# A change to a kernel

A Trainium2 kernel in raw Bass. Each change is traced through the code before it is run; then its result is given, and at the end why.

## The inputs

From the reference program:

~~~python
kernel_name = 'mk_flamingo_gated_d1_seqx_r4_ac5af8'
~~~

The reference program's inputs, by name, type and shape:

~~~text
x: float32 [32, 128, 256]
ctx_1024: float32 [32, 128, 256]
mask_BxS2_bk1: bool [32, 128]
g_xattn: float32 [1]
g_ffn: float32 [1]
L0_xattn_Wq: float32 [256, 256]
L0_xattn_bq: float32 [256]
L0_xattn_Wk: float32 [256, 256]
L0_xattn_bk: float32 [256]
L0_xattn_Wv: float32 [256, 256]
L0_xattn_bv: float32 [256]
L0_xattn_Wo: float32 [256, 256]
L0_xattn_bo: float32 [256]
L0_ffn_fast_b: float32 [16, 16]
L0_ffn_w_fc: float32 [1024, 256]
L0_ffn_w_proj: float32 [256, 1024]
L0_ffn_u: float32 [1024, 16]
L0_ffn_v: float32 [16, 256]
L0_ffn_gate: float32 []
~~~

## The kernel

This version passes the check below. Parts that the changes do not touch are left out, as marked.

~~~python
from contextlib import ExitStack
import concourse.bass as bass
from concourse import mybir
F32 = mybir.dt.float32
F32R = mybir.dt.float32r
BF16 = mybir.dt.bfloat16
ALU = mybir.AluOpType
ACT = mybir.ActivationFunctionType
AX_X = mybir.AxisListType.X
P = 128
SEQS, SEQ, D = 32, 128, 256
HEADS = 16
DEPTH = D // HEADS
HID = 1024
RANK = 16
SG = 4
GROUPS = SEQS // SG
TOK = SG * SEQ
DC = D // P
HC = HID // P
QUARTERS = HEADS // 4
STEPS = SG * QUARTERS
STRIP = 32
PROB_BUFFERS = 3
MIX_LAG = 2
LAST_TAIL = (("Turn4", 0), ("Norm4", 0), ("Turn2", 1), ("Turn2Low", 2), ("Out", 3), ("OutSum", 3))
STATS2_AT, NORM2_AT, TURN3_AT, LOW_RANK_AT = 3, 5, (6, 7), 8
LOAD_AT, BIAS_AT = 7, 14
X_CTX_AT, X_STATS_AT, X_NORM_AT = 5, 11, 14
UP_AT = (9, 10, 11, 12, 13, 14, 15, 16)
UP_LAG = 1
X_TURN_AT = (16, 17)
X_PROJ_AT = (3, 5, 7, 9)
X_VAL_AT = (11, 13, 15)
STACK0_AT = 13
DOWN_AT = (2, 3, 5, 8, 11, 13, 15, 17)
TAIL_LAGS = (("Evict", 0), ("Turn4", 1), ("Norm4", 1), ("Turn2", 2), ("Turn2Low", 3), ("Out", 4), ("OutSum", 4))
EXP_STEPS = STEPS + MIX_LAG
MAX_SLOTS = 5
EPS = 1e-5
SCALE_MIN = 1e-5
MASKED = 1e30
K_PARTS = [0, 0, 1, 1, 0, 2]
Q_PARTS = [0, 1, 0, 1, 2, 0]
ROWS_QK = DEPTH * len(K_PARTS)
ROW_MASK = ROWS_QK
ROW_MAX = ROWS_QK + 1
ROWS_S1 = ROWS_QK + 1
ROWS_S2 = ROWS_QK + 4
def schedule(first, last):
    at = [[] for _ in range(STEPS + EXP_STEPS)]
    def put(slot, distance, name, *arg):
        if not (first and distance < 0 or last and distance > 0):
            at[slot].append((distance, name, *arg))
    for name, slot in LAST_TAIL:
        put(slot, -1, name, SG - 1)
    put(0, 0, "XVal", SG - 1)
    put(1, 0, "XValSum", SG - 1)
    for name, slot in (("Stats2", STATS2_AT), ("Norm2", NORM2_AT), ("Keep", NORM2_AT)):
        put(slot, -1, name)
    for half, slot in enumerate(TURN3_AT):
        put(slot, -1, "Turn3", half)
        put(slot + 1, -1, "Turn3Low", half)
    put(LOW_RANK_AT, -1, "LowRank")
    put(LOW_RANK_AT + 1, -1, "LowRankLow")
    put(LOAD_AT, 0, "Load")
    put(0, 1, "XLoad")
    put(X_CTX_AT, 1, "XCtx")
    put(X_STATS_AT, 1, "XStats")
    put(X_NORM_AT, 1, "XNorm")
    put(STEPS // 2, 0, "Shift", 0)
    put(STEPS // 2 + 1, 0, "ShiftTurn", 0)
    put(STEPS - 1, 0, "Shift", 1)
    put(BIAS_AT, 0, "Bias")
    if first:
        put(STEPS - 1, 0, "Prepare")
    put(STEPS + 1, 0, "ShiftTurn", 1)
    for u, slot in enumerate(UP_AT):
        put(slot, -1, "Up", u)
        put(slot + UP_LAG, -1, "UpLow", u)
    for half, slot in enumerate(X_TURN_AT):
        put(slot, 1, "XTurn", half)
        put(slot + 1, 1, "XTurnLow", half)
    for m, slot in enumerate(X_PROJ_AT):
        put(STEPS + slot, 1, "XProj", m)
        put(STEPS + slot + 1, 1, "XParts", m)
    for b, slot in enumerate(X_VAL_AT):
        put(STEPS + slot, 1, "XVal", b)
        put(STEPS + slot + 1, 1, "XValSum", b)
    for b in range(SG - 1):
        for name, lag in TAIL_LAGS:
            put(STEPS + QUARTERS * (b + 1) + MIX_LAG - 1 + lag, 0, name, b)
    put(STEPS + QUARTERS * SG + MIX_LAG - 1, 0, "Evict", SG - 1)
    for n, slot in enumerate(DOWN_AT):
        put(STEPS + slot, -1, "Down", n)
        if n % 2 == 1:
            put(min(STEPS + slot + 1, len(at) - 1), -1, "Gain", n // 2)
    put(STEPS + STACK0_AT, 1, "XStack", 0)
    put(len(at) - 1, -1, "Store")
    put(len(at) - 1, 1, "XStack", 1)
    steps = []
    for s in range(len(at)):
        if s < STEPS:
            steps.append((0, "Max", s))
        elif s < 2 * STEPS:
            steps.append((0, "Exp", s - STEPS))
        if 0 <= s - STEPS - MIX_LAG < STEPS:
            steps.append((0, "Mix", s - STEPS - MIX_LAG))
        steps += at[s]
    return steps
def stages_x0():
    turns = [step for half in range(2) for step in (("XTurn", half), ("XTurnLow", half))]
    projections = [[("XProj", m), ("XParts", m)] for m in range(2 * DC)]
    values = [step for b in range(SG - 1) for step in (("XVal", b), ("XValSum", b))]
    return [("XStats",), ("XNorm",), ("Weights", 0), *turns, ("XCtx",), *projections[0], *projections[1],
            ("Weights", 1), *projections[2], *projections[3], *values, ("XStack", 0), ("XStack", 1), ("LoadF",)]
def stages_last():
    ups = [step for u in range(HC) for step in (("Up", u), ("UpLow", u))]
    downs = [step for b in range(SG) for step in (("Down", 2 * b), ("Down", 2 * b + 1), ("Gain", b))]
    return [("Turn4", SG - 1), ("Norm4", SG - 1), ("Turn2", SG - 1), ("Turn2Low", SG - 1), ("Out", SG - 1), ("OutSum", SG - 1),
            ("Stats2",), ("Norm2",), ("Keep",), ("Turn3", 0), ("Turn3", 1), ("Turn3Low", 0), ("Turn3Low", 1), ("LowRank",),
            ("LowRankLow",), *ups, *downs, ("Store",)]
def walk(engine, stages):
    def turn(g, first=False, last=False):
        for distance, name, *arg in schedule(first, last):
            if name in stages:
                stages[name](g + distance, *arg)
    for name, *arg in stages_x0():
        if name in stages:
            stages[name](0, *arg)
    turn(0, first=True)
    with engine.Fori(1, GROUPS - 1) as g:
        turn(g)
    turn(GROUPS - 1, last=True)
    for name, *arg in stages_last():
        if name in stages:
            stages[name](GROUPS - 1, *arg)
def need(engine, sem, count):
    if isinstance(count, int) and count <= 0:
        return
    engine.wait_ge(sem, count)
def build_block(nc, x, ctx_t, mask, g_xattn, g_ffn, wq, bq, wk, bk, wv, bv, wo, bo,
                fast_b_t, w_fc_t, w_proj_t, u_t8, v, gate, out):
    with ExitStack() as stack:
        def sb(name, shape, dt):
            return stack.enter_context(nc.sbuf_tensor(name, shape, dt))
        def psum(name, shape):
            return stack.enter_context(nc.psum_tensor(name, shape, F32))
        def sem(name):
            return stack.enter_context(nc.semaphore(name))
# ... lines 151 to 160 left out
        gates = sb("gates", [P, 4], F32)
# ... lines 162 to 167 left out
        v_in = sb("v_in", [RANK, D], F32)
        fb_in = sb("fb_in", [RANK, RANK], F32)
        fv = sb("fv", [P, DC, RANK], F32)
        fv_hi = sb("fv_hi", [P, DC, RANK], F32R)
        fv_rows = sb("fv_rows", [P, DC, P // RANK, RANK], F32R)
        u_rows = sb("u_rows", [P, HID], F32R)
# ... lines 174 to 190 left out
        qk = sb("qk", [P, 2, TOK], F32)
        rest = sb("rest", [P, TOK], F32)
        parts = sb("parts", [P, 2 * DC, 3, TOK], BF16)
        vals = sb("vals", [P, SG, HEADS, STRIP], F32)
        q_stack = sb("q_stack", [P, HEADS, TOK], BF16)
        k_stack = sb("k_stack", [P, HEADS, TOK], BF16)
# ... lines 197 to 214 left out
        with ExitStack() as early:
            def early_sb(name, shape):
                return early.enter_context(nc.sbuf_tensor(name, shape, F32))
            fc_in = early_sb("fc_in", [P, DC, HID])
            pj_in = early_sb("pj_in", [P, HC, D])
            fc_abs = early_sb("fc_abs", [P, DC, HID])
            pj_abs = early_sb("pj_abs", [P, HC, D])
            half_scale = early_sb("half_scale", [P, 2, HID])
            scale_row = early_sb("scale_row", [P, HID])
            u_in = early_sb("u_in", [P, HID])
# ... lines 225 to 233 left out
        scratch_qk = nc.dram_tensor("scratch_qk", (2, 3, D, TOK), BF16, kind="Internal").ap()
        scratch_max = nc.dram_tensor("scratch_max", (3, HEADS, TOK), BF16, kind="Internal").ap()
        scratch_mask = nc.dram_tensor("scratch_mask", (GROUPS, TOK), BF16, kind="Internal").ap()
        w_loaded = [sem("wq_wk_loaded"), sem("wv_wo_loaded")]
        fc_loaded = sem("fc_loaded")
        small_loaded = sem("small_loaded")
        low_loaded = sem("low_loaded")
# ... lines 241 to 243 left out
        consts_made = sem("consts_made")
        pool_consts = sem("pool_consts")
# ... lines 246 to 252 left out
        sums_read = sem("sums_read")
        over_half = sem("over_half")
        scales_made = sem("scales_made")
        tern_made = sem("tern_made")
        low_made = sem("low_made")
# ... lines 258 to 262 left out
        x_var_made = sem("x_var_made")
        x_rstd_made = sem("x_rstd_made")
# ... lines 265 to 271 left out
        qk_biased = sem("qk_biased")
        part_high = sem("part_high")
        part_rest = sem("part_rest")
        part_low = sem("part_low")
        parts_written = [sem(f"parts_written{m}") for m in range(2 * DC)]
        k_stacked = [sem(f"k_stacked{half}") for half in range(2)]
        q_stacked = [sem(f"q_stacked{half}") for half in range(2)]
# ... lines 279 to 324 left out
        SMALL_LOADS, LOW_LOADS, POOL_CONSTS, STACK_CONSTS = 8, 3, 6, 3
        stack_k_loads = len(K_PARTS) + 1
        stack_q_loads = len(Q_PARTS)
        FV_COL = D + HC
        block = stack.enter_context(nc.Block())
        @block.sync
        def _(sp):
# ... lines 332 to 337 left out
            def load(g):
                need(sp, x1_kept, g)
                if isinstance(g, int) and g == 0:
                    sp.wait_ge(w_split, 2)
                sp.dma_start(x1[:, :, :], x[bass.ds(SG * g, SG)].rearrange("b p d -> p b d")).then_inc(res_loaded, 16)
            def shift(g, half):
                cols = slice(half * TOK // 2, (half + 1) * TOK // 2)
                sp.wait_ge(max_rows_made, 2 * g + half + 1)
                sp.dma_start(scratch_max.rearrange("n h t -> (n h) t")[:, cols], max_rows[:, cols]
                             ).then_inc(max_written[half], 16)
                sp.wait_ge(max_written[half], 16 * (g + 1))
                sp.dma_start(q_stack[ROW_MAX:ROW_MAX + 3, :, cols], scratch_max[:, :, cols]
                             ).then_inc(max_loaded[half], 16)
            def x_proj(g, m):
                sp.wait_ge(part_low, 2 * DC * g + m + 1)
                sp.dma_start(scratch_qk[m // DC].rearrange("n (c p) t -> c p n t", p=P)[m % DC],
                             parts[:, m, :, :]).then_inc(parts_written[m], 16)
            def x_stack(g, half):
                cols = slice(half * TOK // 2, (half + 1) * TOK // 2)
                need(sp, s2_done, STEPS * (g - 1) + (half + 1) * STEPS // 2)
                for which, names, tile, done in ((0, Q_PARTS, q_stack, q_stacked), (1, K_PARTS, k_stack, k_stacked)):
                    if half == 0:
                        for c in range(DC):
                            sp.wait_ge(parts_written[DC * which + c], 16 * (g + 1))
                    for n, part in enumerate(names):
                        sp.dma_start(tile[DEPTH * n:DEPTH * (n + 1), :, cols],
                                     scratch_qk[which, part, :, cols].rearrange("(h d) t -> d h t", d=DEPTH)
                                     ).then_inc(done[half], 16)
                row = scratch_mask[bass.ds(g, 1), cols]
                sp.dma_start(k_stack[ROW_MASK:ROW_MASK + 1, :, cols],
                             row.unsqueeze(1).to_broadcast([1, HEADS, TOK // 2])).then_inc(k_stacked[half], 16)
            def store(g):
                sp.wait_ge(out_made, SG * (g + 1))
                sp.dma_start(out[bass.ds(SG * g, SG)].rearrange("b p d -> p b d"), kept[:, :, :]).then_inc(stored, 16)
            def load_weights(half):
                for n in (2 * half, 2 * half + 1):
                    sp.dma_start(w_in[:, n, :, :], (wq, wk, wv, wo)[n].rearrange("(c p) n -> p c n", p=P)
                                 ).then_inc(w_loaded[half], 16)
            def load_ffn(g):
                sp.dma_start(fc_in[:, :, :], w_fc_t.rearrange("(c p) n -> p c n", p=P)).then_inc(fc_loaded, 16)
                sp.dma_start(pj_in[:, :, :], w_proj_t.rearrange("(c p) n -> p c n", p=P)).then_inc(fc_loaded, 16)
                sp.dma_start(v_in[:, :], v).then_inc(low_loaded, 16)
                sp.dma_start(fb_in[:, :], fast_b_t).then_inc(low_loaded, 16)
                sp.dma_start(u_in[:, :], u_t8).then_inc(low_loaded, 16)
            sp.dma_start(x_in[:, :, :], x[0:SG].rearrange("b p d -> p b d")).then_inc(x_loaded, 16)
            load_weights(0)
            for n, b in enumerate((bq, bk)):
                sp.dma_start(bias_qk[:, n, :], b).then_inc(small_loaded, 16)
            for n, s in enumerate((g_xattn, g_ffn, gate)):
                sp.dma_start(gates[:, n:n + 1], s.partition_broadcast(P)).then_inc(small_loaded, 16)
            for tile, b in ((bias_v, bv), (bias_o, bo)):
                sp.dma_start(tile[:, :], b.partition_broadcast(P)).then_inc(small_loaded, 16)
            sp.dma_start(mask_in[:, :], mask.rearrange("(g s) k -> g (s k)", s=SG)).then_inc(small_loaded, 16)
            sp.dma_start(c_in[:, :, :], ctx_t[:, 0:TOK].rearrange("(c p) t -> p c t", p=P)).then_inc(c_loaded, 16)
            load_weights(1)
            sp.wait_ge(mask_made, 1)
            sp.dma_start(scratch_mask, mask_row[:, :]).then_inc(mask_written, 16)
            sp.wait_ge(consts_made, STACK_CONSTS)
            sp.wait_ge(mask_written, 16)
            walk(sp, {"XLoad": x_load, "Load": load, "ShiftTurn": shift, "XParts": x_proj, "XStack": x_stack,
                      "LoadF": load_ffn, "Store": store})
            sp.wait_ge(stored, 16 * GROUPS)
        @block.tensor
        def _(pe):
            def split_product(dst, pairs):
                for n, (lhs, rhs) in enumerate(pairs):
                    mm = pe.matmul(dst, lhs, rhs, start=n == 0, stop=n == len(pairs) - 1)
                return mm
            def prepare(g):
                pe.wait_ge(low_loaded, 16 * LOW_LOADS)
                for c in range(DC):
                    pe.matmul(bank_mix[:, FV_COL + c * RANK:FV_COL + (c + 1) * RANK], v_in[:, c * P:(c + 1) * P],
                                   fb_in[:, :], start=True, stop=True)
                pe.wait_ge(abs_made, 2)
                pe.wait_ge(consts_made, STACK_CONSTS)
                for n in range(2):
                    split_product(bank_f[:, n, :], [(ones[:, :], fc_abs[:, c, n * 512:(n + 1) * 512]) for c in range(DC)])
                split_product(bank_mix[:, 0:D], [(ones[:, :], pj_abs[:, c, :]) for c in range(HC)])
                for u in range(HC):
                    mm = split_product(bank_mix[:, D + u:D + u + 1],
                                       [(fc_abs[:, c, u * P:(u + 1) * P], ones[:, 0:1]) for c in range(DC)])
                mm.then_inc(sums_made, 1)
# ... lines 420 to 430 left out
            def x_proj(g, m):
                which, c = m // DC, m % DC
                hi, lo = (xt_hi, xt_lo) if which == 0 else (ct_hi, ct_lo)
                if m == 0:
                    pe.wait_ge(xt_lo_made, 2 * g + 2)
                    need(pe, w_split, 1)
                else:
                    pe.wait_ge(qk_biased, 2 * DC * g + m)
                if m == DC:
                    pe.wait_ge(ct_hi_made, g + 1)
                    pe.wait_ge(ct_lo_made, g + 1)
                cols = slice(c * P, (c + 1) * P)
                split_product(bank_x[:, :], [(w[:, which, k, cols], t[:, k, :])
                                             for w, t in ((w_hi, hi), (w_lo, hi), (w_hi, lo)) for k in range(DC)]
                              ).then_inc(qk_projected, 1)
# ... lines 446 to 471 left out
            def shift(g, half):
                pe.wait_ge(max_split, 2 * g + half + 1)
                if half == 0:
                    need(pe, nt_lo_made, 2 * g)
                else:
                    pe.wait_ge(max_rows_made, 2 * g + 1)
                rows = bank_t[0:MAX_SLOTS * HEADS, 0, 0:TOK // 2].bitcast(BF16)
                for b in range(2 * half, 2 * half + 2):
                    mm = pe.transpose(rows[:, b * SEQ:(b + 1) * SEQ],
                                      max_parts[:, b, :, :].rearrange("p n h -> p (n h)"), ident16[:, :])
                mm.then_inc(max_turned, 1)
# ... lines 483 to 526 left out
            def out_proj(g, b):
                pe.wait_ge(at_lo_made, SG * g + b + 1)
                split_product(bank_t[:, 0, 0:D], [(t[:, k, :], w[:, 3, k, :])
                                                  for w, t in ((w_hi, at_hi), (w_lo, at_hi), (w_hi, at_lo)) for k in range(DC)]
                              ).then_inc(o_projected, 1)
# ... lines 532 to 539 left out
            def low_rank(g):
                pe.wait_ge(nt_lo_made, 2 * (g + 1))
                need(pe, low_made, 2)
                split_product(bank_f[:, 0, :], [(fv_rows[:, k, :, :].rearrange("p a r -> p (a r)"), t[:, k, :])
                                                for t in (nt_hi, nt_lo) for k in range(DC)]).then_inc(low_summed, 1)
# ... lines 545 to 581 left out
        def _(act):
# ... lines 583 to 591 left out
            def prepare(g):
                act.wait_ge(fc_loaded, 32)
                for w, w_abs in ((fc_in, fc_abs), (pj_in, pj_abs)):
                    act.activation(w_abs[:, :, :], w[:, :, :], ACT.Abs).then_inc(abs_made, 1)
                act.wait_ge(abs_made, 2)
                for w in (fc_in, pj_in):
                    act.activation(w[:, :, :], w[:, :, :], ACT.Sign).then_inc(signs_made, 1)
            def x_turn(g, half):
                act.wait_ge(x_turned, 2 * g + half + 1)
                need(act, qk_projected, 2 * DC * g)
                act.activation(xt_hi[:, :, 2 * half * SEQ:2 * (half + 1) * SEQ],
                               bank_x[:, :].rearrange("p (c t) -> p c t", c=DC), ACT.Copy).then_inc(xt_hi_made, 1)
            def x_ctx(g):
                act.wait_ge(c_loaded, 16 * (g + 1))
                need(act, v_projected, SG * g)
                act.activation(ct_hi[:, :, :], c_in[:, :, :], ACT.Copy).then_inc(ct_hi_made, 1)
            def x_proj(g, m):
                act.wait_ge(qk_projected, 2 * DC * g + m + 1)
                need(act, part_rest, 2 * DC * g + m - 1)
                act.activation(qk[:, m % 2, :], bank_x[:, :], ACT.Identity,
                               bias=bias_qk[:, m // DC, m % DC:m % DC + 1]).then_inc(qk_biased, 1)
            def shift(g, half):
                cols = slice(half * TOK // 2, (half + 1) * TOK // 2)
                act.wait_ge(max_turned, 2 * g + half + 1)
                need(act, max_written[half], 16 * g)
                act.activation(max_rows[:, cols], bank_t[0:3 * HEADS, 0, 0:TOK // 2].bitcast(BF16)[:, cols], ACT.Copy
                               ).then_inc(max_rows_made, 1)
            def exp_scores(g, s):
                act.wait_ge(s2_done, STEPS * g + s + 1)
                need(act, mix_done, STEPS * g + max(0, s + 1 - PROB_BUFFERS))
                act.activation(probs[:, s % PROB_BUFFERS, :, :].rearrange("p n t -> p (n t)"), bank_score[:, s % 2, :], ACT.Exp,
                               scale=float(DEPTH) ** -0.5).then_inc(exp_done, 1)
            def turn2(g, b):
                act.wait_ge(attn_turned, SG * g + b + 1)
                need(act, o_projected, SG * g + b)
                act.activation(at_hi[:, :, :], bank_t[:, 1, 0:D].rearrange("p (c t) -> p c t", c=DC), ACT.Copy
                               ).then_inc(at_hi_made, 1)
# ... lines 629 to 639 left out
            def low_rank(g):
                act.wait_ge(low_summed, g + 1)
                act.activation(low_rows[:, :], bank_f[:, 0, :], ACT.Copy).then_inc(low_hi_made, 1)
            def up(g, u):
                act.wait_ge(up_done, HC * g + u + 1)
                if u >= 2:
                    act.wait_ge(square_made, HC * g + u - 1)
                act.activation(relu[:, u % 2, :], bank_f[:, (u + 1) % 2, :], ACT.Relu, scale=fc_scale[:, u:u + 1]
                               ).then_inc(relu_made, 1)
                act.wait_ge(relu_made, HC * g + u + 1)
                act.activation(sq_hi[:, u, :], relu[:, u % 2, :], ACT.Square).then_inc(sq_hi_made, 1)
            walk(act, {"Weights": weights, "Prepare": prepare, "XTurn": x_turn, "XCtx": x_ctx, "XProj": x_proj, "ShiftTurn": shift, "Exp": exp_scores, "Turn2": turn2,
                       "Keep": keep, "Turn3": turn3, "LowRank": low_rank, "Up": up})
        @block.vector
        def _(dve):
            def weights(g, half):
                pair = slice(2 * half, 2 * half + 2)
                if half == 0:
# ... lines 658 to 668 left out
            def prepare(g):
                dve.wait_ge(sums_made, 1)
                dve.tensor_scalar(scale_row[:, :], bank_f[:, :, :].rearrange("p a n -> p (a n)"), 1.0 / D, SCALE_MIN,
                                  ALU.mult, ALU.max).then_inc(scales_made, 1)
                dve.tensor_scalar(fc_scale[:, :], bank_mix[:, D:D + HC], 1.0 / D, SCALE_MIN, ALU.mult, ALU.max
                                  ).then_inc(scales_made, 1)
                dve.tensor_scalar(pj_scale[:, :], bank_mix[:, 0:D], 1.0 / HID, SCALE_MIN, ALU.mult, ALU.max
                                  ).then_inc(sums_read, 1)
                dve.wait_ge(scales_made, 2)
                dve.wait_ge(sums_read, 1)
                dve.tensor_scalar(half_scale[:, 0, :], scale_row[:, :], 0.5, None, ALU.mult).then_inc(scales_made, 1)
                dve.tensor_scalar(pj_half[:, :], pj_scale[:, :], 0.5, None, ALU.mult).then_inc(scales_made, 1)
                dve.tensor_scalar(pj_gain[:, :], pj_scale[:, :], gates[:, 1:2], None, ALU.mult).then_inc(scales_made, 1)
                dve.tensor_copy(fv[:, :, :], bank_mix[:, FV_COL:FV_COL + DC * RANK].rearrange("p (c r) -> p c r", c=DC)
                                ).then_inc(sums_read, 1)
                dve.wait_ge(scales_made, 5)
                for c in range(DC):
                    last = dve.tensor_tensor(fc_abs[:, c, :], fc_abs[:, c, :], half_scale[:, 0, :], ALU.is_gt)
                last.then_inc(over_half, 1)
                last = dve.tensor_tensor(pj_abs[:, :, :], pj_abs[:, :, :],
                                         pj_half[:, :].unsqueeze(1).to_broadcast([P, HC, D]), ALU.is_gt)
                last.then_inc(over_half, 1)
                dve.reciprocal(half_scale[:, 1, :], scale_row[:, :]).then_inc(scales_made, 1)
                dve.tensor_scalar(u_in[:, :], u_in[:, :], gates[:, 2:3], None, ALU.mult).then_inc(scales_made, 1)
                dve.wait_ge(sums_read, 2)
                dve.tensor_copy(fv_hi[:, :, :], fv[:, :, :]).then_inc(scales_made, 1)
                dve.wait_ge(scales_made, 8)
                dve.tensor_tensor(u_in[:, :], u_in[:, :], half_scale[:, 1, :], ALU.mult).then_inc(scales_made, 1)
                for a in range(0, P // RANK, 2):
                    dve.tensor_copy(fv_rows[:, :, a, :], fv_hi[:, :, :].bitcast(F32))
                    dve.tensor_tensor(fv_rows[:, :, a + 1, :], fv[:, :, :], fv_hi[:, :, :].bitcast(F32), ALU.subtract)
                dve.wait_ge(scales_made, 9)
                dve.tensor_copy(u_rows[:, :], u_in[:, :]).then_inc(low_made, 1)
                dve.wait_ge(low_made, 1)
                for q in (1, 3):
                    rows = slice(32 * q, 32 * (q + 1))
                    last = dve.tensor_tensor(u_rows[rows, :], u_in[rows, :], u_rows[rows, :].bitcast(F32), ALU.subtract)
                last.then_inc(low_made, 1)
            def x_stats(g):
                dve.wait_ge(x_loaded, 16 * (g + 1))
                need(dve, x_rstd_made, g)
                for b in range(SG):
                    last = dve.bn_stats(x_stat[:, b, :], x_in[:, b, :])
                last.then_inc(x_counted, 1)
                dve.wait_ge(x_counted, g + 1)
                dve.memset(hold[:, :], 0.0)
                for b in range(SG):
                    last = dve.bn_aggr(x_mean[:, b, :], x_stat[:, b, :])
                last.then_inc(x_averaged, 1)
# ... lines 718 to 727 left out
            def x_proj(g, m):
                dve.wait_ge(qk_biased, 2 * DC * g + m + 1)
                need(dve, parts_written[m], 16 * g)
                dve.tensor_copy(parts[:, m, 0, :], qk[:, m % 2, :]).then_inc(part_high, 1)
# ... lines 732 to 745 left out
            def shift(g, half):
                bs = slice(2 * half, 2 * half + 2)
                done = 2 * g + half + 1
                dve.wait_ge(max_taken, STEPS * g + (half + 1) * STEPS // 2)
                need(dve, max_turned, 2 * g)
                dve.tensor_scalar(max_parts[:, bs, 0, :], maxima[:, bs, :], -1.0, None, ALU.mult).then_inc(max_high, 1)
                dve.wait_ge(max_high, done)
                dve.scalar_tensor_tensor(max_rest[:, bs, :], maxima[:, bs, :], -1.0, max_parts[:, bs, 0, :], ALU.mult,
                                         ALU.subtract).then_inc(max_rest_made, 1)
                dve.wait_ge(max_rest_made, done)
                dve.tensor_copy(max_parts[:, bs, 1, :], max_rest[:, bs, :]).then_inc(max_mid, 1)
                dve.wait_ge(max_mid, done)
                dve.tensor_tensor(max_parts[:, bs, 2, :], max_rest[:, bs, :], max_parts[:, bs, 1, :], ALU.subtract
                                  ).then_inc(max_split, 1)
            def evict(g, b):
                dve.wait_ge(mix_done, STEPS * g + QUARTERS * (b + 1))
                need(dve, mix_turned, SG * g + b)
                dve.tensor_copy(mix_t[:, :], bank_mix[:, :]).then_inc(mix_evicted, 1)
# ... lines 764 to 771 left out
            def turn2(g, b):
                dve.wait_ge(at_hi_made, SG * g + b + 1)
                dve.tensor_tensor(at_lo[:, :, :], bank_t[:, 1, 0:D].rearrange("p (c t) -> p c t", c=DC),
                                  at_hi[:, :, :].bitcast(F32), ALU.subtract).then_inc(at_lo_made, 1)
# ... lines 776 to 799 left out
            def low_rank(g):
                dve.wait_ge(low_hi_made, g + 1)
                dve.tensor_tensor(low_rows[64:P, :], bank_f[64:P, 0, :], low_rows[64:P, :].bitcast(F32), ALU.subtract
                                  ).then_inc(low_lo_made, 1)
# ... lines 804 to 808 left out
            def down(g, b):
                dve.wait_ge(down_done, SG * g + b + 1)
                if b >= 2:
                    dve.wait_ge(out_made, SG * g + b - 1)
                dve.tensor_tensor(y[:, b % 2, :], bank_f[:, (b + 1) % 2, 0:D], pj_gain[:, :], ALU.mult).then_inc(y_made, 1)
            dve.memset(max_parts[:, :, :, :], 0.0)
            dve.memset(ones[:, :], 1.0).then_inc(consts_made, 1)
            dve.memset(q_stack[ROWS_QK:P, :, :], 1.0).then_inc(consts_made, 1)
            dve.memset(k_stack[ROWS_QK:P, :, :], 1.0).then_inc(consts_made, 1)
            walk(dve, {"Weights": weights, "Prepare": prepare, "XStats": x_stats, "XNorm": x_normalise, "XTurnLow": x_turn,
                       "XParts": x_proj, "XValSum": x_val, "Max": take_max, "Shift": shift, "Evict": evict, "Norm4": turn4,
                       "Turn2Low": turn2, "OutSum": out_proj, "Stats2": stats2, "Norm2": norm2, "Turn3Low": turn3,
                       "LowRankLow": low_rank, "UpLow": up, "Gain": down})
        @block.gpsimd
        def _(pool):
            def prepare(g):
                for n, (tern, w_sign, over) in enumerate(((fc_tern, fc_in, fc_abs), (pj_tern, pj_in, pj_abs))):
                    pool.wait_ge(signs_made, n + 1)
                    pool.wait_ge(over_half, n + 1)
                    pool.tensor_tensor(tern[:, :, :], w_sign[:, :, :], over[:, :, :], ALU.mult).then_inc(tern_made, 1)
            def x_stats(g):
                pool.wait_ge(x_averaged, g + 1)
                pool.tensor_tensor(x_var[:, :], x_mean[:, :, 1], eps[:, :], ALU.add).then_inc(x_var_made, 1)
                pool.wait_ge(x_var_made, g + 1)
                need(pool, x_normed, SG * g)
                pool.tensor_tensor(x_rstd[:, :], x_var[:, :], power[:, :], ALU.pow).then_inc(x_rstd_made, 1)
            def x_ctx(g):
                pool.wait_ge(ct_hi_made, g + 1)
                pool.tensor_tensor(ct_lo[:, :, :], c_in[:, :, :], ct_hi[:, :, :].bitcast(F32), ALU.subtract
                                   ).then_inc(ct_lo_made, 1)
            def x_proj(g, m):
                pool.wait_ge(part_high, 2 * DC * g + m + 1)
                pool.tensor_tensor(parts[:, m, 1, :], qk[:, m % 2, :], parts[:, m, 0, :], ALU.subtract)
                need(pool, part_low, 2 * DC * g + m)
                pool.tensor_tensor(rest[:, :], qk[:, m % 2, :], parts[:, m, 0, :], ALU.subtract).then_inc(part_rest, 1)
                pool.wait_ge(part_rest, 2 * DC * g + m + 1)
                pool.tensor_tensor(parts[:, m, 2, :], rest[:, :], parts[:, m, 1, :], ALU.subtract
                                   ).then_inc(part_low, 1)
            def bias(g):
                pool.wait_ge(res_loaded, 16 * (g + 1))
                if isinstance(g, int) and g == 0:
                    pool.wait_ge(gates_made, 2)
                for b in range(SG):
                    last = pool.tensor_tensor(x1[:, b, :], x1[:, b, :], bias_o[:, :], ALU.add)
                last.then_inc(res_biased, 1)
            def stats2(g):
                pool.wait_ge(n_averaged, g + 1)
                pool.tensor_tensor(n_var[:, :], n_mean[:, :, 1], eps[:, :], ALU.add).then_inc(n_var_made, 1)
                pool.wait_ge(n_var_made, g + 1)
                need(pool, x1_normed, SG * g)
                pool.tensor_tensor(n_rstd[:, :], n_var[:, :], power[:, :], ALU.pow).then_inc(n_rstd_made, 1)
            def up(g, u):
                pool.wait_ge(relu_made, HC * g + u + 1)
                if u >= 2:
                    pool.wait_ge(sq_lo_made, HC * g + u - 1)
                pool.tensor_tensor(square[:, u % 2, :], relu[:, u % 2, :], relu[:, u % 2, :], ALU.mult
                                   ).then_inc(square_made, 1)
            def down(g, b):
                pool.wait_ge(y_made, SG * g + b + 1)
                pool.tensor_tensor(kept[:, b, :], y[:, b % 2, :], kept[:, b, :], ALU.add).then_inc(out_made, 1)
            pool.memset(power[:, :], -0.5)
            pool.memset(eps[:, :], EPS).then_inc(pool_consts, 1)
            pool.memset(ident[:, :], 0.0).then_inc(pool_consts, 1)
            pool.memset(ident16[:, :], 0.0).then_inc(pool_consts, 1)
            pool.wait_ge(pool_consts, 3)
            for tile in (ident, ident16):
                pool.affine_select(out=tile[:, :], in_=tile[:, :], compare_op=ALU.not_equal, fill=1.0, base=0,
                                   pattern=[[-1, P]], channel_multiplier=1).then_inc(pool_consts, 1)
            pool.memset(vals[:, :, :, :], 1.0).then_inc(pool_consts, 1)
            walk(pool, {"XStats": x_stats, "XCtx": x_ctx, "XParts": x_proj, "Bias": bias, "Stats2": stats2,
                        "Prepare": prepare, "Up": up, "Gain": down})
def kernel(**inputs):
    import numpy as np
    import concourse.bacc as bacc
    from concourse.bass_utils import run_bass_kernel_spmd
    def laid_out(a):
        return np.ascontiguousarray(a)
    take = {name: np.asarray(a) for name, a in inputs.items()}
    arrays = {
        "x": take["x"],
        "ctx_t": take["ctx_1024"].reshape(SEQS * SEQ, D).T,
        "mask": take["mask_BxS2_bk1"],
        "g_xattn": take["g_xattn"],
        "g_ffn": take["g_ffn"],
        "wq": take["L0_xattn_Wq"], "bq": take["L0_xattn_bq"].reshape(DC, P).T,
        "wk": take["L0_xattn_Wk"], "bk": take["L0_xattn_bk"].reshape(DC, P).T,
        "wv": take["L0_xattn_Wv"], "bv": take["L0_xattn_bv"],
        "wo": take["L0_xattn_Wo"], "bo": take["L0_xattn_bo"],
        "fast_b_t": take["L0_ffn_fast_b"].T,
        "w_fc_t": take["L0_ffn_w_fc"].T,
        "w_proj_t": take["L0_ffn_w_proj"].T,
        "u_t8": np.tile(take["L0_ffn_u"].T, (P // RANK, 1)),
        "v": take["L0_ffn_v"],
        "gate": take["L0_ffn_gate"].reshape(1),
    }
    nc = bacc.Bacc("TRN2", target_bir_lowering=False, num_devices=1)
    feed, args = {}, {}
    for name, a in arrays.items():
        a = laid_out(a)
        feed[f"in_{name}"] = a
        args[name] = nc.dram_tensor(f"in_{name}", a.shape, mybir.dt.from_np(a.dtype), kind="ExternalInput").ap()
    args["out"] = nc.dram_tensor("out_x", (SEQS, SEQ, D), F32, kind="ExternalOutput").ap()
    build_block(nc, **args)
    result = run_bass_kernel_spmd(nc, [feed], core_ids=[0])
    return result.results[0]["out_x"]
~~~

## The check

Each version is built for the chip and then run in the instruction-level simulator with its race detector on. The run must end, and the outputs must be finite and agree with the reference within bounds. A version can fail by a data race, a semaphore race, a deadlock, NaN or inf, wrong values, a read of memory that it has not written, or a refusal by the build. The simulator fills memory that was never written with NaN and refuses most reads of bytes that still belong to an earlier tile.

## Change 1, to the kernel above

~~~diff
--- before.py
+++ after.py
@@ -25,17 +25,16 @@
 MIX_LAG = 2
 LAST_TAIL = (("Turn4", 0), ("Norm4", 0), ("Turn2", 1), ("Turn2Low", 2), ("Out", 3), ("OutSum", 3))
 STATS2_AT, NORM2_AT, TURN3_AT, LOW_RANK_AT = 3, 5, (6, 7), 8
-LOAD_AT, BIAS_AT = 7, 14
-X_CTX_AT, X_STATS_AT, X_NORM_AT = 5, 11, 14
-UP_AT = (9, 10, 11, 12, 13, 14, 15, 16)
+X_CTX_AT, X_TURN_AT, X_LOAD_AT, LOAD_AT = 1, (2, 4), 5, 7
+UP_AT = (10, 11, 13, 14, 16, 17, 19, 20)
 UP_LAG = 1
-X_TURN_AT = (16, 17)
-X_PROJ_AT = (3, 5, 7, 9)
-X_VAL_AT = (11, 13, 15)
-STACK0_AT = 13
-DOWN_AT = (2, 3, 5, 8, 11, 13, 15, 17)
+X_PROJ_AT = (9, 12, 15, 18)
+BIAS_AT = 22
+X_VAL_AT = (24, 28, 31)
+DOWN_AT = (21, 22, 25, 26, 27, 29, 31, 33)
+STACK0_AT, X_STATS_AT, X_NORM_AT = 26, 24, 28
 TAIL_LAGS = (("Evict", 0), ("Turn4", 1), ("Norm4", 1), ("Turn2", 2), ("Turn2Low", 3), ("Out", 4), ("OutSum", 4))
-EXP_STEPS = STEPS + MIX_LAG
+SLOTS = 2 * STEPS + MIX_LAG
 MAX_SLOTS = 5
 EPS = 1e-5
 SCALE_MIN = 1e-5
@@ -47,59 +46,65 @@
 ROW_MAX = ROWS_QK + 1
 ROWS_S1 = ROWS_QK + 1
 ROWS_S2 = ROWS_QK + 4
-def schedule(first, last):
-    at = [[] for _ in range(STEPS + EXP_STEPS)]
+def schedule(before, after):
+    at = [[] for _ in range(SLOTS)]
     def put(slot, distance, name, *arg):
-        if not (first and distance < 0 or last and distance > 0):
-            at[slot].append((distance, name, *arg))
+        if -before <= distance <= after:
+            at[min(slot, SLOTS - 1)].append((distance, name, *arg))
+    put(STEPS + STEPS + MIX_LAG - 1, 0, "Evict", SG - 1)
+    for b in range(SG - 1):
+        for name, lag in TAIL_LAGS[:1]:
+            put(STEPS + QUARTERS * (b + 1) + MIX_LAG - 1 + lag, 0, name, b)
+    for b in range(SG - 1):
+        for name, lag in TAIL_LAGS[1:]:
+            put(STEPS + QUARTERS * (b + 1) + MIX_LAG - 1 + lag, 0, name, b)
     for name, slot in LAST_TAIL:
         put(slot, -1, name, SG - 1)
-    put(0, 0, "XVal", SG - 1)
-    put(1, 0, "XValSum", SG - 1)
-    for name, slot in (("Stats2", STATS2_AT), ("Norm2", NORM2_AT), ("Keep", NORM2_AT)):
-        put(slot, -1, name)
+    put(STEPS // 2, 0, "Shift", 0)
+    put(STEPS // 2 + 1, 0, "ShiftTurn", 0)
+    put(STEPS - 1, 0, "Shift", 1)
+    put(STEPS + 1, 0, "ShiftTurn", 1)
+    put(LOAD_AT, 0, "Load")
+    put(BIAS_AT, 0, "Bias")
+    put(STATS2_AT, -1, "Stats2")
+    put(NORM2_AT, -1, "Norm2")
+    put(NORM2_AT, -1, "Keep")
     for half, slot in enumerate(TURN3_AT):
         put(slot, -1, "Turn3", half)
         put(slot + 1, -1, "Turn3Low", half)
     put(LOW_RANK_AT, -1, "LowRank")
     put(LOW_RANK_AT + 1, -1, "LowRankLow")
-    put(LOAD_AT, 0, "Load")
-    put(0, 1, "XLoad")
-    put(X_CTX_AT, 1, "XCtx")
-    put(X_STATS_AT, 1, "XStats")
-    put(X_NORM_AT, 1, "XNorm")
-    put(STEPS // 2, 0, "Shift", 0)
-    put(STEPS // 2 + 1, 0, "ShiftTurn", 0)
-    put(STEPS - 1, 0, "Shift", 1)
-    put(BIAS_AT, 0, "Bias")
-    if first:
-        put(STEPS - 1, 0, "Prepare")
-    put(STEPS + 1, 0, "ShiftTurn", 1)
     for u, slot in enumerate(UP_AT):
         put(slot, -1, "Up", u)
         put(slot + UP_LAG, -1, "UpLow", u)
+    for n, slot in enumerate(DOWN_AT):
+        put(slot, -1, "Down", n)
+        if n % 2 == 1:
+            put(slot + 1, -1, "Gain", n // 2)
+    put(0, 0, "XVal", SG - 1)
+    put(1, 0, "XValSum", SG - 1)
+    put(X_CTX_AT, 1, "XCtx")
     for half, slot in enumerate(X_TURN_AT):
         put(slot, 1, "XTurn", half)
         put(slot + 1, 1, "XTurnLow", half)
+    put(X_LOAD_AT, 2, "XLoad")
     for m, slot in enumerate(X_PROJ_AT):
-        put(STEPS + slot, 1, "XProj", m)
-        put(STEPS + slot + 1, 1, "XParts", m)
+        put(slot, 1, "XProj", m)
+        for n, name in enumerate(("XHigh", "XMid", "XLow")):
+            put(slot + 1 + (n > 0), 1, name, m)
     for b, slot in enumerate(X_VAL_AT):
-        put(STEPS + slot, 1, "XVal", b)
-        put(STEPS + slot + 1, 1, "XValSum", b)
-    for b in range(SG - 1):
-        for name, lag in TAIL_LAGS:
-            put(STEPS + QUARTERS * (b + 1) + MIX_LAG - 1 + lag, 0, name, b)
-    put(STEPS + QUARTERS * SG + MIX_LAG - 1, 0, "Evict", SG - 1)
-    for n, slot in enumerate(DOWN_AT):
-        put(STEPS + slot, -1, "Down", n)
-        if n % 2 == 1:
-            put(min(STEPS + slot + 1, len(at) - 1), -1, "Gain", n // 2)
-    put(STEPS + STACK0_AT, 1, "XStack", 0)
-    put(len(at) - 1, -1, "Store")
-    put(len(at) - 1, 1, "XStack", 1)
+        put(slot, 1, "XVal", b)
+        put(slot + 1, 1, "XValSum", b)
+    put(X_STATS_AT, 2, "XStats")
+    put(X_NORM_AT, 2, "XNorm")
+    put(STACK0_AT, 1, "XStack", 0)
+    put(2 * STEPS, 1, "XStack", 1)
+    put(SLOTS - 1, -1, "Store")
+    if not before:
+        for n in range(3):
+            put(STEPS + 2 + 4 * n, 0, "PrepareU", n)
     steps = []
-    for s in range(len(at)):
+    for s in range(SLOTS):
         if s < STEPS:
             steps.append((0, "Max", s))
         elif s < 2 * STEPS:
@@ -108,33 +113,31 @@
             steps.append((0, "Mix", s - STEPS - MIX_LAG))
         steps += at[s]
     return steps
-def stages_x0():
-    turns = [step for half in range(2) for step in (("XTurn", half), ("XTurnLow", half))]
-    projections = [[("XProj", m), ("XParts", m)] for m in range(2 * DC)]
-    values = [step for b in range(SG - 1) for step in (("XVal", b), ("XValSum", b))]
-    return [("XStats",), ("XNorm",), ("Weights", 0), *turns, ("XCtx",), *projections[0], *projections[1],
-            ("Weights", 1), *projections[2], *projections[3], *values, ("XStack", 0), ("XStack", 1), ("LoadF",)]
-def stages_last():
-    ups = [step for u in range(HC) for step in (("Up", u), ("UpLow", u))]
-    downs = [step for b in range(SG) for step in (("Down", 2 * b), ("Down", 2 * b + 1), ("Gain", b))]
-    return [("Turn4", SG - 1), ("Norm4", SG - 1), ("Turn2", SG - 1), ("Turn2Low", SG - 1), ("Out", SG - 1), ("OutSum", SG - 1),
-            ("Stats2",), ("Norm2",), ("Keep",), ("Turn3", 0), ("Turn3", 1), ("Turn3Low", 0), ("Turn3Low", 1), ("LowRank",),
-            ("LowRankLow",), *ups, *downs, ("Store",)]
+def stages_before():
+    turns = [step for half in range(2) for step in ((0, "XTurn", half), (0, "XTurnLow", half))]
+    projections = [[(0, name, m) for name in ("XProj", "XHigh", "XMid", "XLow")] for m in range(2 * DC)]
+    values = [step for b in range(SG - 1) for step in ((0, "XVal", b), (0, "XValSum", b))]
+    return [(0, "XStats"), (0, "Ones"), (0, "XNorm"), (0, "Weights", 0), *turns, (0, "XCtx"), (1, "XLoad"), *projections[0],
+            *projections[1], (0, "Weights", 1), *projections[2], *projections[3], (0, "XStack", 0), (0, "XStack", 1),
+            *values, (0, "Prepare"), (1, "XStats"), (1, "XNorm")]
+def stages_after():
+    tail = [(0, name, SG - 1) for name, slot in LAST_TAIL]
+    turns = [(0, name, half) for name in ("Turn3", "Turn3Low") for half in range(2)]
+    ups = [(0, "Up", 0)] + [step for u in range(1, HC) for step in ((0, "Up", u), (0, "UpLow", u - 1))] + [(0, "UpLow", HC - 1)]
+    downs = [step for b in range(SG) for step in ((0, "Down", 2 * b), (0, "Down", 2 * b + 1), (0, "Gain", b))]
+    return [*tail, (0, "Stats2"), (0, "Norm2"), (0, "Keep"), *turns, (0, "LowRank"), (0, "LowRankLow"), *ups, *downs, (0, "Store")]
 def walk(engine, stages):
-    def turn(g, first=False, last=False):
-        for distance, name, *arg in schedule(first, last):
+    def run(g, steps):
+        for distance, name, *arg in steps:
             if name in stages:
                 stages[name](g + distance, *arg)
-    for name, *arg in stages_x0():
-        if name in stages:
-            stages[name](0, *arg)
-    turn(0, first=True)
-    with engine.Fori(1, GROUPS - 1) as g:
-        turn(g)
-    turn(GROUPS - 1, last=True)
-    for name, *arg in stages_last():
-        if name in stages:
-            stages[name](GROUPS - 1, *arg)
+    run(0, stages_before())
+    run(0, schedule(0, 2))
+    with engine.Fori(1, GROUPS - 2) as g:
+        run(g, schedule(1, 2))
+    run(GROUPS - 2, schedule(1, 1))
+    run(GROUPS - 1, schedule(1, 0))
+    run(GROUPS - 1, stages_after())
 def need(engine, sem, count):
     if isinstance(count, int) and count <= 0:
         return
@@ -272,6 +275,7 @@
         qk_biased = sem("qk_biased")
         part_high = sem("part_high")
         part_rest = sem("part_rest")
+        part_mid = sem("part_mid")
         part_low = sem("part_low")
         parts_written = [sem(f"parts_written{m}") for m in range(2 * DC)]
         k_stacked = [sem(f"k_stacked{half}") for half in range(2)]
@@ -355,6 +359,9 @@
             def x_stack(g, half):
                 cols = slice(half * TOK // 2, (half + 1) * TOK // 2)
                 need(sp, s2_done, STEPS * (g - 1) + (half + 1) * STEPS // 2)
+                row = scratch_mask[bass.ds(g, 1), cols]
+                sp.dma_start(k_stack[ROW_MASK:ROW_MASK + 1, :, cols],
+                             row.unsqueeze(1).to_broadcast([1, HEADS, TOK // 2])).then_inc(k_stacked[half], 16)
                 for which, names, tile, done in ((0, Q_PARTS, q_stack, q_stacked), (1, K_PARTS, k_stack, k_stacked)):
                     if half == 0:
                         for c in range(DC):
@@ -363,9 +370,6 @@
                         sp.dma_start(tile[DEPTH * n:DEPTH * (n + 1), :, cols],
                                      scratch_qk[which, part, :, cols].rearrange("(h d) t -> d h t", d=DEPTH)
                                      ).then_inc(done[half], 16)
-                row = scratch_mask[bass.ds(g, 1), cols]
-                sp.dma_start(k_stack[ROW_MASK:ROW_MASK + 1, :, cols],
-                             row.unsqueeze(1).to_broadcast([1, HEADS, TOK // 2])).then_inc(k_stacked[half], 16)
             def store(g):
                 sp.wait_ge(out_made, SG * (g + 1))
                 sp.dma_start(out[bass.ds(SG * g, SG)].rearrange("b p d -> p b d"), kept[:, :, :]).then_inc(stored, 16)
@@ -373,12 +377,6 @@
                 for n in (2 * half, 2 * half + 1):
                     sp.dma_start(w_in[:, n, :, :], (wq, wk, wv, wo)[n].rearrange("(c p) n -> p c n", p=P)
                                  ).then_inc(w_loaded[half], 16)
-            def load_ffn(g):
-                sp.dma_start(fc_in[:, :, :], w_fc_t.rearrange("(c p) n -> p c n", p=P)).then_inc(fc_loaded, 16)
-                sp.dma_start(pj_in[:, :, :], w_proj_t.rearrange("(c p) n -> p c n", p=P)).then_inc(fc_loaded, 16)
-                sp.dma_start(v_in[:, :], v).then_inc(low_loaded, 16)
-                sp.dma_start(fb_in[:, :], fast_b_t).then_inc(low_loaded, 16)
-                sp.dma_start(u_in[:, :], u_t8).then_inc(low_loaded, 16)
             sp.dma_start(x_in[:, :, :], x[0:SG].rearrange("b p d -> p b d")).then_inc(x_loaded, 16)
             load_weights(0)
             for n, b in enumerate((bq, bk)):
@@ -390,12 +388,16 @@
             sp.dma_start(mask_in[:, :], mask.rearrange("(g s) k -> g (s k)", s=SG)).then_inc(small_loaded, 16)
             sp.dma_start(c_in[:, :, :], ctx_t[:, 0:TOK].rearrange("(c p) t -> p c t", p=P)).then_inc(c_loaded, 16)
             load_weights(1)
+            sp.dma_start(fc_in[:, :, :], w_fc_t.rearrange("(c p) n -> p c n", p=P)).then_inc(fc_loaded, 16)
+            sp.dma_start(pj_in[:, :, :], w_proj_t.rearrange("(c p) n -> p c n", p=P)).then_inc(fc_loaded, 16)
+            sp.dma_start(v_in[:, :], v).then_inc(low_loaded, 16)
+            sp.dma_start(fb_in[:, :], fast_b_t).then_inc(low_loaded, 16)
+            sp.dma_start(u_in[:, :], u_t8).then_inc(low_loaded, 16)
             sp.wait_ge(mask_made, 1)
             sp.dma_start(scratch_mask, mask_row[:, :]).then_inc(mask_written, 16)
             sp.wait_ge(consts_made, STACK_CONSTS)
             sp.wait_ge(mask_written, 16)
-            walk(sp, {"XLoad": x_load, "Load": load, "ShiftTurn": shift, "XParts": x_proj, "XStack": x_stack,
-                      "LoadF": load_ffn, "Store": store})
+            walk(sp, {"XLoad": x_load, "Load": load, "ShiftTurn": shift, "XLow": x_proj, "XStack": x_stack, "Store": store})
             sp.wait_ge(stored, 16 * GROUPS)
         @block.tensor
         def _(pe):
@@ -610,6 +612,9 @@
                 need(act, part_rest, 2 * DC * g + m - 1)
                 act.activation(qk[:, m % 2, :], bank_x[:, :], ACT.Identity,
                                bias=bias_qk[:, m // DC, m % DC:m % DC + 1]).then_inc(qk_biased, 1)
+            def x_mid(g, m):
+                act.wait_ge(part_rest, 2 * DC * g + m + 1)
+                act.activation(parts[:, m, 1, :], rest[:, :], ACT.Copy).then_inc(part_mid, 1)
             def shift(g, half):
                 cols = slice(half * TOK // 2, (half + 1) * TOK // 2)
                 act.wait_ge(max_turned, 2 * g + half + 1)
@@ -648,7 +653,7 @@
                                ).then_inc(relu_made, 1)
                 act.wait_ge(relu_made, HC * g + u + 1)
                 act.activation(sq_hi[:, u, :], relu[:, u % 2, :], ACT.Square).then_inc(sq_hi_made, 1)
-            walk(act, {"Weights": weights, "Prepare": prepare, "XTurn": x_turn, "XCtx": x_ctx, "XProj": x_proj, "ShiftTurn": shift, "Exp": exp_scores, "Turn2": turn2,
+            walk(act, {"Weights": weights, "Prepare": prepare, "XTurn": x_turn, "XCtx": x_ctx, "XProj": x_proj, "XMid": x_mid, "ShiftTurn": shift, "Exp": exp_scores, "Turn2": turn2,
                        "Keep": keep, "Turn3": turn3, "LowRank": low_rank, "Up": up})
         @block.vector
         def _(dve):
@@ -688,22 +693,26 @@
                 last = dve.tensor_tensor(pj_abs[:, :, :], pj_abs[:, :, :],
                                          pj_half[:, :].unsqueeze(1).to_broadcast([P, HC, D]), ALU.is_gt)
                 last.then_inc(over_half, 1)
-                dve.reciprocal(half_scale[:, 1, :], scale_row[:, :]).then_inc(scales_made, 1)
-                dve.tensor_scalar(u_in[:, :], u_in[:, :], gates[:, 2:3], None, ALU.mult).then_inc(scales_made, 1)
-                dve.wait_ge(sums_read, 2)
-                dve.tensor_copy(fv_hi[:, :, :], fv[:, :, :]).then_inc(scales_made, 1)
-                dve.wait_ge(scales_made, 8)
-                dve.tensor_tensor(u_in[:, :], u_in[:, :], half_scale[:, 1, :], ALU.mult).then_inc(scales_made, 1)
-                for a in range(0, P // RANK, 2):
-                    dve.tensor_copy(fv_rows[:, :, a, :], fv_hi[:, :, :].bitcast(F32))
-                    dve.tensor_tensor(fv_rows[:, :, a + 1, :], fv[:, :, :], fv_hi[:, :, :].bitcast(F32), ALU.subtract)
-                dve.wait_ge(scales_made, 9)
-                dve.tensor_copy(u_rows[:, :], u_in[:, :]).then_inc(low_made, 1)
-                dve.wait_ge(low_made, 1)
-                for q in (1, 3):
-                    rows = slice(32 * q, 32 * (q + 1))
-                    last = dve.tensor_tensor(u_rows[rows, :], u_in[rows, :], u_rows[rows, :].bitcast(F32), ALU.subtract)
-                last.then_inc(low_made, 1)
+            def prepare_low(g, step):
+                if step == 0:
+                    dve.reciprocal(half_scale[:, 1, :], scale_row[:, :]).then_inc(scales_made, 1)
+                elif step == 1:
+                    dve.tensor_scalar(u_in[:, :], u_in[:, :], gates[:, 2:3], None, ALU.mult).then_inc(scales_made, 1)
+                    dve.wait_ge(sums_read, 2)
+                    dve.tensor_copy(fv_hi[:, :, :], fv[:, :, :]).then_inc(scales_made, 1)
+                    dve.wait_ge(scales_made, 8)
+                    dve.tensor_tensor(u_in[:, :], u_in[:, :], half_scale[:, 1, :], ALU.mult).then_inc(scales_made, 1)
+                    for a in range(0, P // RANK, 2):
+                        dve.tensor_copy(fv_rows[:, :, a, :], fv_hi[:, :, :].bitcast(F32))
+                        dve.tensor_tensor(fv_rows[:, :, a + 1, :], fv[:, :, :], fv_hi[:, :, :].bitcast(F32), ALU.subtract)
+                else:
+                    dve.wait_ge(scales_made, 9)
+                    dve.tensor_copy(u_rows[:, :], u_in[:, :]).then_inc(low_made, 1)
+                    dve.wait_ge(low_made, 1)
+                    for q in (1, 3):
+                        rows = slice(32 * q, 32 * (q + 1))
+                        last = dve.tensor_tensor(u_rows[rows, :], u_in[rows, :], u_rows[rows, :].bitcast(F32), ALU.subtract)
+                    last.then_inc(low_made, 1)
             def x_stats(g):
                 dve.wait_ge(x_loaded, 16 * (g + 1))
                 need(dve, x_rstd_made, g)
@@ -813,14 +822,18 @@
                 dve.tensor_tensor(y[:, b % 2, :], bank_f[:, (b + 1) % 2, 0:D], pj_gain[:, :], ALU.mult).then_inc(y_made, 1)
             dve.memset(max_parts[:, :, :, :], 0.0)
             dve.memset(ones[:, :], 1.0).then_inc(consts_made, 1)
-            dve.memset(q_stack[ROWS_QK:P, :, :], 1.0).then_inc(consts_made, 1)
-            dve.memset(k_stack[ROWS_QK:P, :, :], 1.0).then_inc(consts_made, 1)
-            walk(dve, {"Weights": weights, "Prepare": prepare, "XStats": x_stats, "XNorm": x_normalise, "XTurnLow": x_turn,
-                       "XParts": x_proj, "XValSum": x_val, "Max": take_max, "Shift": shift, "Evict": evict, "Norm4": turn4,
+            walk(dve, {"Weights": weights, "Prepare": prepare, "PrepareU": prepare_low, "XStats": x_stats, "XNorm": x_normalise, "XTurnLow": x_turn,
+                       "XHigh": x_proj, "XValSum": x_val, "Max": take_max, "Shift": shift, "Evict": evict, "Norm4": turn4,
                        "Turn2Low": turn2, "OutSum": out_proj, "Stats2": stats2, "Norm2": norm2, "Turn3Low": turn3,
                        "LowRankLow": low_rank, "UpLow": up, "Gain": down})
         @block.gpsimd
         def _(pool):
+            def ones_rows(g):
+                pool.wait_ge(pool_consts, POOL_CONSTS)
+                pool.memset(q_stack[ROWS_QK:P, :, :], 1.0).then_inc(consts_made, 1)
+                pool.wait_ge(consts_made, 2)
+                pool.memset(k_stack[ROWS_QK:P, :, :], 1.0).then_inc(consts_made, 1)
+                pool.wait_ge(consts_made, STACK_CONSTS)
             def prepare(g):
                 for n, (tern, w_sign, over) in enumerate(((fc_tern, fc_in, fc_abs), (pj_tern, pj_in, pj_abs))):
                     pool.wait_ge(signs_made, n + 1)
@@ -836,12 +849,12 @@
                 pool.wait_ge(ct_hi_made, g + 1)
                 pool.tensor_tensor(ct_lo[:, :, :], c_in[:, :, :], ct_hi[:, :, :].bitcast(F32), ALU.subtract
                                    ).then_inc(ct_lo_made, 1)
-            def x_proj(g, m):
+            def x_rest(g, m):
                 pool.wait_ge(part_high, 2 * DC * g + m + 1)
-                pool.tensor_tensor(parts[:, m, 1, :], qk[:, m % 2, :], parts[:, m, 0, :], ALU.subtract)
                 need(pool, part_low, 2 * DC * g + m)
                 pool.tensor_tensor(rest[:, :], qk[:, m % 2, :], parts[:, m, 0, :], ALU.subtract).then_inc(part_rest, 1)
-                pool.wait_ge(part_rest, 2 * DC * g + m + 1)
+            def x_low(g, m):
+                pool.wait_ge(part_mid, 2 * DC * g + m + 1)
                 pool.tensor_tensor(parts[:, m, 2, :], rest[:, :], parts[:, m, 1, :], ALU.subtract
                                    ).then_inc(part_low, 1)
             def bias(g):
@@ -875,7 +888,7 @@
                 pool.affine_select(out=tile[:, :], in_=tile[:, :], compare_op=ALU.not_equal, fill=1.0, base=0,
                                    pattern=[[-1, P]], channel_multiplier=1).then_inc(pool_consts, 1)
             pool.memset(vals[:, :, :, :], 1.0).then_inc(pool_consts, 1)
-            walk(pool, {"XStats": x_stats, "XCtx": x_ctx, "XParts": x_proj, "Bias": bias, "Stats2": stats2,
+            walk(pool, {"XStats": x_stats, "XCtx": x_ctx, "XHigh": x_rest, "XLow": x_low, "Ones": ones_rows, "Bias": bias, "Stats2": stats2,
                         "Prepare": prepare, "Up": up, "Gain": down})
 def kernel(**inputs):
     import numpy as np
~~~

### Trace

1. Hunks in order.
- Constants: new slots. `X_TURN_AT` (2, 4), `X_LOAD_AT` 5, `X_PROJ_AT` (9, 12, 15, 18), `UP_AT`, `DOWN_AT`, `X_VAL_AT`, `BIAS_AT` 22, `STACK0_AT` 26; `SLOTS` = 34.
- `schedule(before, after)`: distances up to 2 for XLoad, XStats, XNorm; XParts split into XHigh, XMid, XLow; Prepare removed, PrepareU at slots 18, 22, 26 in the first turn.
- `stages_before`, `stages_after`, `walk`: Ones and Prepare in the prologue, group 1's XLoad, XStats, XNorm there; `Fori(1, GROUPS - 2)`.
- New semaphore `part_mid`.
- SP `x_stack`: the mask-row DMA into `k_stack` moves first.
- SP: the `fc_in`, `pj_in`, `v_in`, `fb_in`, `u_in` loads move up front.
- ACT `x_mid`: copies `rest` to `parts[:, m, 1, :]`.
- DVE: `prepare` split, `prepare_low` touches `half_scale`, `u_in`, `fv_hi`, `fv_rows`, `u_rows`.
- DVE loses the `q_stack`/`k_stack` memsets; Pool `ones_rows` takes them, on `consts_made`.
- Pool `x_proj` becomes `x_rest` and `x_low`.

2. `consts_made`. DVE gives +1 after `memset(ones)`. Pool waits `pool_consts >= 6` (eps, ident, ident16, two selects, vals: 6, equal to `POOL_CONSTS`), gives +1 for `q_stack`, waits `>= 2`, gives +1 for `k_stack`, waits `>= 3`. Can the wait for 2 be met by different increments? The third increment sits behind that wait, so 2 needs exactly the first two, and 3 needs all. No wait for 1 is printed. SP and PE wait for `STACK_CONSTS` = 3. Ones follows Pool's `x_stats(0)`, which needs `x_averaged` 1 from `x_loaded`, issued before SP's wait, so no cycle forms. Partitions 96 to 127 are an SBUF memset, legal for GpSimd.

3. The parts chain, n = 4g + m. DVE writes `parts[:, m, 0]` after `qk_biased` n+1 and `parts_written[m] >= 16g`. Pool `x_rest` waits `part_high` n+1 and `part_low` n, writes `rest`. ACT `x_mid` waits `part_rest` n+1; Pool `x_low` waits `part_mid` n+1; SP waits `part_low` n+1. Is `rest` overwritten while ACT reads it? `part_low` n follows `part_mid` n, which fires on completion of that read. Is `parts[:, m, 1]` overwritten under the previous store? `part_rest` descends from `part_high`, behind DVE's `parts_written` wait. `qk[:, m % 2]` reuse is held by `need(act, part_rest, n - 1)`. Slots for m = 0: XProj 9, XHigh 10, XMid and XLow 11; next XProj 12. Queue order matches the chain.

4. Mask-row DMA. It now precedes the `parts_written` waits but follows `need(sp, s2_done, ...)` and, for g = 0, `consts_made` 3 and `mask_written`. For g+1 in turn g, half 0 needs `s2_done` 16g+8 (Exp 7, slot 23, before 26); half 1 needs 16g+16 (slot 31, before 32). `k_stacked[half]` still gets 7 increments. This closes.

5. Early loads go to their own `early_sb` tiles on `fc_loaded` and `low_loaded`, counts unchanged. Lines 225 to 233 and the bodies of down, x_load, x_val, x_normalise, turn3, weights and PE's up are left out; nothing is assumed of them.

6. Prepare on PSUM. PE `prepare` writes `bank_mix` and `bank_f` before Max 0; DVE reads them after `sums_made`, last with `tensor_copy(fv...)` raising `sums_read` to 2. PE's first Mix at slot 18 follows its `shift(0, 0)` at slot 9, whose wait for `max_split` 1 covers DVE's earlier reads in `prepare`: DVE raises `max_split` on a compute instruction of its own `shift`, after `prepare`. This closes.

7. `prepare_low` counts. `scales_made` is 5 after `prepare`, 6 after step 0, 8 after the `u_in` scale and `fv_hi` copy, 9 after the product. Waits 8 and 9 match. `u_in` was loaded per `low_loaded`, seen through PE's wait and `sums_made`. `low_made` 2 comes at slot 26 of turn 0, before LowRank of turn 1 at slot 8. Step 0 reads `scale_row`, covered by the earlier wait for 2. Sound.

8. `bank_t` at ShiftTurn 1. PE `shift(g, 1)` at slot 17 waits `max_rows_made` 2g+1; ACT reads after `max_turned`. ShiftTurn 0 at slot 9 waits `nt_lo_made` 2g, raised by Turn3Low at slots 7 and 8. These slots are unchanged.

9. `bank_x`, shared by XTurn and XProj, and possibly XVal. Previously XVal(0, 3) at slot 0 was followed by XTurn at 16; now XTurn(g+1, 0) is at slot 2, XValSum at 1. ACT `x_turn` waits `qk_projected` 4(g+1): XProj of group g ran in turn g−1, so it is met. XTurnLow 1 at slot 5 gives `xt_lo_made` 2g+4 before XProj 0 at 9. XProj m > 0 waits `qk_biased` n, so ACT has read the bank. After XProj 3 at 18, the next writer XVal at 24 has left-out waits; stage order XVal 3, XTurn, XProj, XVal 0..2 is unchanged, so pairwise waits keep their meaning.

10. `xt_hi` and `ct_hi` reuse. ACT `x_ctx(g+1)` at slot 1 waits `c_loaded` 16(g+2) and `v_projected` 4(g+1), raised by XVal(g, 3) at slot 0. XLoad(g+2) at slot 5 of turn g follows XCtx(g+1) at 1; in the prologue XLoad(1) follows XCtx(0). `x_in` is rewritten for g+2 after XNorm(g+1), slot 28 of turn g−1; for turn 0, XNorm(1) in the prologue. The normalised tile of g+2 (slot 28) is written after XTurn(g+1) at 2 and 4; in the prologue XNorm(1) follows the turns of 0. SP's XLoad(1) precedes XLow stores and needs only earlier stages, so no cycle is visible.

11. `bank_f` order: LowRank 8, LowRankLow 9, Up 10 to 20, UpLow to 21, Down 21 to 33. At slot 21 `put` lists UpLow 7 before Down 0. ACT `up` u ≥ 2 waits `square_made` u−1; Pool's `up` runs in the same slot. In `stages_after` UpLow u−1 trails Up u; Pool `up(u)` waits `sq_lo_made` u−1, from UpLow u−2, issued earlier on DVE. Gains land at 23, 27, 30 and min(34, 33) = 33, before Store. Up now interleaves with ACT Exp 0 to 4, which `exp_scores` orders only on `s2_done` and `mix_done`; no backward dependency appears.

12. Bias at 22, after Load at 7; OutSum b = 0 at slot 21 + 4 = 25 follows it. In turn 0 `gates_made` and `w_split` come from the prologue. At slot 33 Evict 3 is now first; its `mix_turned` 4g+3 comes from Turn4 b = 2 at slot 30. Trip ranges: turn 0, loop 1..5, turn 6 without distance 2, turn 7 without 1: XLoad reaches group 7 from turn 5, group indices never pass 7.

13. Weighing. No printed line shows a certain fault. The riskiest new access is ACT's write of `parts[:, m, 1, :]` and read of `rest`, closed by `act.wait_ge(part_rest, ...)` and `need(pool, part_low, ...)`. Residual risk lies in left-out waits that rested on the old slot order (early-tile reuse by later `prepare_low`, the `consts_made` pair from two engines). A race is possible there; a pass is the likelier outcome.

Verdict before the run: it passes the check (chance of passing: 57 in 100).

### Result

The version failed with a data race.

~~~text
RaceCondition: Serialization hazard (Pool instruction with Q7 core 6 writing SBUF partitions 96-111 then Pool instruction with Q7 core 0 writing SBUF partitions 96-111): the earlier instruction is Pool instruction #14 and engine Pool is only synchronized with Pool instructions through #13 when the current instruction issues; two Q7 cores both reading, or both writing, the same 16 SBUF partitions at the same time can corrupt data and hang the Pool engine (seen on trn2 hardware). Make the Pool engine wait for the earlier instruction's completion before it issues the current one.
Earlier instruction:
I-4432 :  PL TensorTensor wait:S[x_var_made]>=1 out=[dt.float32@x_rstd_set:[[4, 128], [1, 4]]] in=[dt.float32@x_var_set:[[4, 128], [1, 4]], dt.float32@power_set:[[4, 128], [1, 4]]] op=AluOpType.pow  update:S[x_rstd_made]++1
Current instruction:
I-4434 :  PL Memset wait:S[pool_consts]>=6 out=[dt.bfloat16@q_stack_set+786432:[[8192, 32], [1, 8192]]] mode=Const constant=16256  update:S[consts_made]++1
~~~

## Trying a fix

Pool instruction #14 is the `ALU.pow` of `x_stats(0)`. It covers 128 partitions from 0, so Q7 core 6 writes partitions 96-111 of `x_rstd`. The current instruction is the `q_stack[ROWS_QK:P, :, :]` memset. `ROWS_QK` is 16 * 6 = 96, and cores count from that start, so core 0 writes 96-111. `stages_before` puts `Ones` right after `XStats`. The wait for `x_var_made` orders Pool only through #13, the add. `POOL_CONSTS` counts older constants, and nothing waits for the pow. Moving the memsets into `ones_rows` set this off. The repair here waits for the pow's own increment, `x_rstd_made` 1, inside `ones_rows`; this keeps the stage order. The `k_stack` memset and later Pool work already sit behind `consts_made` waits.

~~~diff
--- before.py
+++ after.py
@@ -831,4 +831,5 @@
             def ones_rows(g):
                 pool.wait_ge(pool_consts, POOL_CONSTS)
+                pool.wait_ge(x_rstd_made, 1)
                 pool.memset(q_stack[ROWS_QK:P, :, :], 1.0).then_inc(consts_made, 1)
                 pool.wait_ge(consts_made, 2)
~~~

The pow raises `x_rstd_made` to 1 on completion, so the memset can no longer overlap it. Only `x_stats(0)` has run on Pool by then, and the second increment is behind this wait, so the count is unambiguous. The pow depends on `x_averaged` and `x_var_made`, neither of which needs `Ones`, so no cycle forms. The remaining risk is a fault hidden so far, such as early-tile reuse or left-out PSUM waits under the new order. Chance of passing: 68 in 100.

The patched version passed the check.

The run confirms that the wait cures the overlap; the patched version was not run on a chip. The memset gives up only its possible overlap with the pow. Two phrases are too wide. "nothing waits for the pow" holds for Pool before the memset, but DVE has `need(dve, x_rstd_made, g)`. "Only `x_stats(0)` has run on Pool" leaves out the constants, such as `pool.memset(power[:, :], -0.5)`.

## Why change 1 failed

Two Q7 cores must not both read, or both write, the same 16 SBUF partitions at once; the message states this rule, and the two tiles that it names are different. The Trainium skill, "GPSIMD Engine Reference", says that consecutive Pool instructions are no barrier between cores. Before the change, VectorE ran these memsets, and the next Pool stage after the pow, `x_ctx`, worked from partition 0, which gives each core its own partitions again.

On a chip. The message reports corruption and hangs seen on trn2; this kernel on a chip is not run.

The trace in hindsight. Step 2 went wrong. It closed with "Partitions 96 to 127 are an SBUF memset, legal for GpSimd", and used "Ones follows Pool's `x_stats(0)`" only to rule out a cycle. It never checked whether `pool_consts >= 6` fenced the memset from all earlier Pool work.

The printed code showed the gap. `ones_rows` waits between its two memsets and after them, but its front wait reaches no further than the constants, while the two instructions of `x_stats(0)` come later.

Step 13 then wrote "No printed line shows a certain fault", which is false. It named `parts[:, m, 1, :]` as the riskiest access and placed the residual risk in left-out waits, while the missing wait lay between printed lines. Step 3 holds: the chain it follows does order that access. Step 5 is wrong on a point that plays no part in this failure: `v_in` and `fb_in` are made with `sb`, not `early_sb`. The other residual risks of step 13 stand unchanged in the patched version, where the simulator raised none of them.

To carry over. When a change moves a compute instruction onto GpSimd, or reorders such instructions there, count the Q7 cores of each operand from its start partition. Where different cores of two Pool instructions both read, or both write, the same 16 partitions, check that the later one is issued only after a wait or an explicit drain that covers the completion of the earlier one, even where the tiles differ and other Pool instructions stand between them.
